# A change to a kernel

A Trainium2 kernel in raw Bass. Each change is traced through the code before it is run; then its result is given, and at the end why.

## The inputs

From the reference program:

~~~python
kernel_name = 'mk_dlrm_tower_d1_rec_r8_62ba59'
~~~

The reference program's inputs, by name, type and shape:

~~~text
dense_ctx: float32 [512, 16]
ids: int32 [512, 32]
tbl_0: float32 [1250, 16]
tbl_1: float32 [125000, 16]
tbl_2: float32 [125000, 16]
tbl_3: float32 [1000, 16]
tbl_4: float32 [1000, 16]
tbl_5: float32 [12500, 16]
tbl_6: float32 [12500, 16]
tbl_7: float32 [1250, 16]
tbl_8: float32 [12500, 16]
tbl_9: float32 [12500, 16]
tbl_10: float32 [12500, 16]
tbl_11: float32 [12500, 16]
tbl_12: float32 [12500, 16]
tbl_13: float32 [125000, 16]
tbl_14: float32 [12500, 16]
tbl_15: float32 [1250, 16]
tbl_16: float32 [125000, 16]
tbl_17: float32 [12500, 16]
tbl_18: float32 [1250, 16]
tbl_19: float32 [1250, 16]
tbl_20: float32 [1000, 16]
tbl_21: float32 [125000, 16]
tbl_22: float32 [125000, 16]
tbl_23: float32 [12500, 16]
tbl_24: float32 [1000, 16]
tbl_25: float32 [1250, 16]
tbl_26: float32 [1000, 16]
tbl_27: float32 [12500, 16]
tbl_28: float32 [1250, 16]
tbl_29: float32 [1000, 16]
tbl_30: float32 [1250, 16]
tbl_31: float32 [12500, 16]
W_top1: float32 [208, 512]
b_top1: float32 [512]
W_top2: float32 [512, 256]
b_top2: float32 [256]
W_top3: float32 [256, 1]
L0_rec_W0: float32 [32, 32, 64]
L0_rec_W1: float32 [32, 64, 64]
L0_rec_W2: float32 [32, 64, 64]
~~~

## The kernel

This version passes the check below.

~~~python
from contextlib import ExitStack
import numpy as np
import concourse.bass as bass
from concourse import mybir
F32 = mybir.dt.float32
BF16 = mybir.dt.bfloat16
I32 = mybir.dt.int32
ALU = mybir.AluOpType
ACT = mybir.ActivationFunctionType
AX_X = mybir.AxisListType.X
B, M, D, H = 512, 32, 16, 64
P = 128
CH = 512
PAIR = 2 * CH
S = PAIR // D
DC = D // 2
NP = B // S
NR = NP // 2
FH = M // 2
OUT1, OUT2, NCTX = 512, 256, 16
T1 = 5
FLAT = T1 - 1
T2 = M * H // P
PARTS = 3
DMA_TILES = (3, 4, 5, 6, 7, 8, 9, 10, 11, 12, 13, 14, 15)
KEPT_TILES = tuple(t for t in range(T2) if t not in DMA_TILES)
ORDER2 = (3, 4, 6, 0, 5, 7, 9, 1, 8, 10, 12, 2, 11, 13, 14, 15)
ORDER3 = DMA_TILES + KEPT_TILES
POOL_TILES = {("L2", 0): (5, 8, 11), ("L3", 0): (5, 8, 11, 14, 0),
              ("L2", 1): (5, 8, 11), ("L3", 1): (5, 8, 11, 14, 0)}
DVE_SLOTS = 6
POOL_SLOTS = 4
BC_SLOTS = 3
GATHERS_FIRST = 11
PAD_AT, TURN_AT, HI_AT, REST_AT, MID_AT, LO_AT, KEEP_AT = 1, 3, 4, 7, 8, 9, 9
WARM_UPS = (14, 9, 12)
WARM_FROM = 6
AHEAD = (12, 13, 14)
TOWER2_AT, TOWER3_AT = (4, 7), 11
ADD_AT = 8
SUM3_AT = 4
def fill_order():
    order = []
    for j in range(2):
        order += [("bc", j, t) for t in ORDER2 if t in KEPT_TILES]
        order += [("rep", j + 1, 0)] + [("shift", j + 1, t) for t in range(FLAT)]
    return order + [("none", 2, 0)] * (-len(order) % BC_SLOTS)
FILLS = fill_order()
REAL_FILLS = [x for x in FILLS if x[0] != "none"]
FIRST_FILLS = 1 + FLAT
COPIES = [x for x in FILLS if x[0] in ("bc", "rep")]
PRODUCTS = [(layer, j, t) for j in range(2) for layer, order in (("L2", ORDER2), ("L3", ORDER3)) for t in order]
DVE_PRODUCTS = [x for x in PRODUCTS if x[2] not in POOL_TILES[x[:2]]]
POOL_PRODUCTS = [x for x in PRODUCTS if x[2] in POOL_TILES[x[:2]]]
assert len(AHEAD) == BC_SLOTS
assert len(DVE_PRODUCTS) % DVE_SLOTS == 0 and len(POOL_PRODUCTS) % POOL_SLOTS == 0
assert all(("L2", j, ORDER2[-1]) in DVE_PRODUCTS and ("L3", j, ORDER3[-1]) in DVE_PRODUCTS for j in range(2))
assert all(x in DVE_PRODUCTS for x in PRODUCTS if x[0] == "L2" and x[2] in KEPT_TILES)
def interaction_tower(nc, ids, starts, table, sel, ident, w0a, w0b, w1, w2, ctx_t,
                      wt1, bt1, wt2, bt2, wt3, x_dram, out):
    with ExitStack() as ctx:
        def sb(name, shape, dt=F32):
            return ctx.enter_context(nc.sbuf_tensor(name, shape, dt))
        def sem(name):
            return ctx.enter_context(nc.semaphore(name))
        idx = sb("idx", [P, FH], I32)
        starts_sb = sb("starts_sb", [P, FH], I32)
        rows = sb("rows", [P, FH], I32)
        emb = sb("emb", [P, 2, FH, D])
        emb_pad = sb("emb_pad", [P, DC, 2 * M])
        sel_sb = sb("sel_sb", [PARTS * M, sel.shape[1]], BF16)
        id_sb = sb("id_sb", [P, S])
        x_hi = sb("x_hi", [2 * M, CH], BF16)
        x_mid = sb("x_mid", [2 * M, CH], BF16)
        x_lo = sb("x_lo", [2 * M, CH], BF16)
        x_rest = sb("x_rest", [2 * M, CH])
        xp = sb("xp", [PARTS * M, 2, PAIR], BF16)
        x_rep = sb("x_rep", [P, PAIR])
        first_rest = sb("first_rest", [2 * M, PAIR])
        x_all = sb("x_all", [2 * M, CH])
        x_swap = sb("x_swap", [2 * M, CH])
        x_bc = sb("x_bc", [P, T2, PAIR])
        xk1 = sb("xk1", [P, PAIR])
        xk2 = sb("xk2", [P, PAIR])
        z1 = sb("z1", [P, T1, PAIR])
        z = sb("z", [P, DVE_SLOTS, PAIR])
        zp = sb("zp", [P, POOL_SLOTS, PAIR])
        relu = sb("relu", [P, 2, CH])
        sums = sb("sums", [P, 3, B])
        w0_sb = sb("w0_sb", [P, T1, H])
        w0b_sb = sb("w0b_sb", [P, FLAT, H])
        w1_sb = sb("w1_sb", [P, T2, H])
        w2_sb = sb("w2_sb", [P, T2, H])
        wt1a_sb = sb("wt1a_sb", [P, OUT1])
        wt1b_sb = sb("wt1b_sb", [H + NCTX, OUT1])
        wt1c_sb = sb("wt1c_sb", [P, OUT1])
        wt2_sb = sb("wt2_sb", [P, OUT1 // P, OUT2])
        wt3_sb = sb("wt3_sb", [P, OUT2 // P])
        bt1_sb = sb("bt1_sb", [P, OUT1 // P])
        bt2_sb = sb("bt2_sb", [P, OUT2 // P])
        h_a = sb("h_a", [P, B])
        h_b = sb("h_b", [H + NCTX, B])
        h1 = z1[:, 0:2, :].rearrange("p a (c b) -> p (a c) b", b=B)
        h2 = z1[:, 2, :].rearrange("p (c b) -> p c b", b=B)
        upper = z1[0:H, 3:5, :].rearrange("p a (c b) -> p (a c) b", b=B)[:, 0:3, :]
        y_sb = z1[0:1, 4, B:2 * B]
        assert PARTS == 3 and PAIR == 2 * CH
        acc = ctx.enter_context(nc.psum_tensor("acc", [P, 2, CH], F32))
        bc = ctx.enter_context(nc.psum_tensor("bc", [P, BC_SLOTS, PAIR], F32))
        s_idx = sem("idx_loaded")
        s_zero = sem("padding_zeroed")
        s_rows = sem("rows_numbered")
        s_padded = sem("rows_padded")
        s_go = sem("gathers_may_start")
        s_nearly = sem("all_but_last_of_first_rows_gathered")
        s_gathered = sem("rows_gathered")
        s_const = sem("x_constants_loaded")
        s_w = sem("layer_weights_loaded")
        s_wt = sem("tower_weights_loaded")
        s_w0 = sem("w0_folded")
        s_first_turned = sem("first_pair_turned")
        s_first_hi = sem("first_pair_hi_split")
        s_first_rest = sem("first_pair_rest_left")
        s_first_mid = sem("first_pair_mid_split")
        s_first_lo = sem("first_pair_lo_split")
        s_turned = sem("rows_turned")
        s_hi = sem("hi_split")
        s_rest = sem("rest_left")
        s_mid = sem("mid_split")
        s_lo = sem("lo_split")
        s_xp = [sem(f"parts_in_place_{j}") for j in range(2)]
        s_fill = sem("psum_filled")
        s_copy = sem("replica_copied")
        s_all = sem("x_all_ready")
        s_swap = sem("x_swapped")
        s_dram = sem("x_in_dram")
        s_xd = {t: sem(f"replica_{t}_loaded") for t in DMA_TILES}
        s_z1 = sem("layer1_products")
        s_z = sem("products_by_vector")
        s_zp = sem("products_by_gpsimd")
        s_used = sem("vector_products_used")
        s_zp_used = sem("gpsimd_products_used")
        s_layer1 = sem("layer1_accumulated")
        s_xk = {n: sem(f"xk{n}_ready") for n in (1, 2)}
        s_relu = {n: sem(f"relu{n}_ready") for n in (1, 2, 3)}
        s_sum = sem("dims_summed")
        s_upper = sem("upper_moved")
        s_h = sem("tower_input_ready")
        s_m1 = sem("tower1_accumulated")
        s_h1 = sem("tower1_ready")
        s_m2 = sem("tower2_accumulated")
        s_h2 = sem("tower2_ready")
        s_m3 = sem("tower3_accumulated")
        s_y = sem("y_ready")
        s_out = sem("out_written")
        block = ctx.enter_context(nc.Block())
        def filled(r, kind, j, t=0):
            return FIRST_FILLS + r * len(REAL_FILLS) + REAL_FILLS.index((kind, j, t)) + 1
        def gathered(p):
            return 16 * (WARM_FROM + FH * p)
        def relu3_read(r, j):
            return pair(r, j) + 1
        def stored(p):
            return 16 * 2 * (p + 1)
        def swapped(p):
            return 16 * 4 * (p + 1)
        def copied(r, kind, j, t=0):
            return 1 + r * len(COPIES) + COPIES.index((kind, j, t)) + 1
        def product(r, layer, j, t):
            return r * len(DVE_PRODUCTS) + DVE_PRODUCTS.index((layer, j, t)) + 1
        def pool_product(r, layer, j, t):
            return r * len(POOL_PRODUCTS) + POOL_PRODUCTS.index((layer, j, t)) + 1
        def product1(r, j, t):
            return T1 * (2 * r + j) + t + 1
        def parts(r):
            return 16 * 2 * PARTS * (r + 1)
        def used(r, layer, j, t):
            return DVE_SLOTS + product(r, layer, j, t)
        def pair(r, j):
            return 2 * r + j + 1
        tower_parts = (slice(0, B - S), slice(B - S, B))
        first_three = bc[0:PARTS * M, FILLS.index(("shift", 2, 1)) % BC_SLOTS, :]
        def chunk(c):
            return slice(c * CH, (c + 1) * CH)
        def tower1_psum(n):
            return bc[:, n // 2, (n % 2) * B:(n % 2 + 1) * B]
        def fill_slot(kind, j, t=0):
            return FILLS.index((kind, j, t)) % BC_SLOTS
        def product_slot(layer, j, t):
            return DVE_PRODUCTS.index((layer, j, t)) % DVE_SLOTS
        def pool_slot(layer, j, t):
            return POOL_PRODUCTS.index((layer, j, t)) % POOL_SLOTS
        def wait_replica(eng, r, layer, j, t):
            if t in DMA_TILES:
                eng.wait_ge(s_xd[t], 16 * 2 * pair(r, j))
            else:
                eng.wait_ge(s_copy, copied(r, "bc", j, t))
        @block.sync
        def _(sp):
            def load_indices(p):
                for g in range(2):
                    sp.dma_start(idx[g * S:(g + 1) * S, :],
                                 ids.rearrange("(p s) (g f) -> p g s f", s=S, g=2)[p, g]).then_inc(s_idx, 16)
            def place_part(n, j):
                for c in range(2):
                    sp.dma_start(xp[n * M:(n + 1) * M, j, chunk(c)],
                                 (x_hi, x_mid, x_lo)[n][c * M:(c + 1) * M, :]).then_inc(s_xp[j], 16)
            load_indices(0)
            sp.dma_start(starts_sb[:], starts).then_inc(s_idx, 16)
            sp.dma_start(sel_sb[:], sel).then_inc(s_const, 16)
            for g in range(2):
                sp.dma_start(id_sb[g * S:(g + 1) * S, :], ident).then_inc(s_const, 16)
            sp.dma_start(w0_sb[:], w0a).then_inc(s_w, 16)
            sp.dma_start(w0b_sb[:], w0b).then_inc(s_w, 16)
            sp.dma_start(w1_sb[:], w1.rearrange("m h k -> (m h) k").rearrange("(t p) k -> p t k", p=P)
                         ).then_inc(s_w, 16)
            sp.dma_start(w2_sb[:], w2.rearrange("m h k -> (m h) k").rearrange("(t p) k -> p t k", p=P)
                         ).then_inc(s_w, 16)
            sp.dma_start(wt1a_sb[:], wt1[0:P, :]).then_inc(s_wt, 16)
            sp.dma_start(wt1b_sb[:], wt1[P:P + H + NCTX, :]).then_inc(s_wt, 16)
            for q in range(2):
                sp.dma_start(wt1c_sb[q * H:(q + 1) * H, :], wt1[P:P + H, :]).then_inc(s_wt, 16)
            sp.dma_start(wt2_sb[:], wt2.rearrange("(t p) n -> p t n", p=P)).then_inc(s_wt, 16)
            sp.dma_start(wt3_sb[:], wt3).then_inc(s_wt, 16)
            sp.dma_start(bt1_sb[:], bt1).then_inc(s_wt, 16)
            sp.dma_start(bt2_sb[:], bt2).then_inc(s_wt, 16)
            sp.dma_start(h_b[H:H + NCTX, :], ctx_t).then_inc(s_wt, 16)
            def store_x(p):
                sp.wait_ge(s_all, p + 1)
                for c in range(2):
                    sp.dma_start(x_dram[p, :, chunk(c)], x_all[c * M:(c + 1) * M, :]).then_inc(s_dram, 16)
            def swap_halves():
                for q in range(0, 2 * M, M):
                    for to, of in ((q, q + M // 2), (q + M // 2, q)):
                        sp.dma_start(x_swap[to:to + M // 2, :], x_all[of:of + M // 2, :]).then_inc(s_swap, 16)
            def load_replicas(p, t):
                for q in range(2):
                    row = x_dram[p, 2 * t + q:2 * t + q + 1, :]
                    sp.dma_start(x_bc[q * H:(q + 1) * H, t, :], row.to_broadcast([H, PAIR])
                                 ).then_inc(s_xd[t], 16)
            sp.wait_ge(s_rows, 1)
            load_indices(1)
            store_x(0)
            swap_halves()
            sp.wait_ge(s_dram, stored(0))
            for t in DMA_TILES:
                load_replicas(0, t)
            def pass_(r, j, load, more):
                p = 2 * r + j
                if load:
                    sp.wait_ge(s_rows, p + 2)
                    load_indices(p + 2)
                if not more:
                    return
                for n, s_part in enumerate((s_hi, s_mid, s_lo)):
                    sp.wait_ge(s_part, p + 1)
                    place_part(n, 1 - j)
                store_x(p + 1)
                sp.wait_ge(s_dram, stored(p + 1))
                swap_halves()
                for t in DMA_TILES:
                    if ("L3", j, t) in DVE_PRODUCTS:
                        sp.wait_ge(s_z, product(r, "L3", j, t))
                    else:
                        sp.wait_ge(s_zp, pool_product(r, "L3", j, t))
                    load_replicas(p + 1, t)
            with sp.Fori(0, NR - 1) as r:
                for j in range(2):
                    pass_(r, j, True, True)
            pass_(NR - 1, 0, False, True)
            sp.wait_ge(s_y, 2)
            sp.dma_start(out.rearrange("b n -> n b"), y_sb).then_inc(s_out, 16)
            sp.wait_ge(s_out, 16)
        @block.gpsimd
        def _(pool):
            def number_rows(p):
                pool.wait_ge(s_idx, 16 * (2 * p + 3))
                nc.gpsimd.tensor_tensor(rows[:], idx[:], starts_sb[:], ALU.add).then_inc(s_rows, 1)
            def gather(j, first, last, s_done=s_gathered):
                for f in range(first, last):
                    nc.gpsimd.indirect_dma_start(
                        emb[:, j, f, :], None, table,
                        bass.IndirectOffsetOnAxis(rows[:, f:f + 1], axis=0)).then_inc(s_done, 16)
            def multiply(r, layer, j):
                xk, s_ready = (xk1, s_xk[1]) if layer == "L2" else (xk2, s_xk[2])
                pool.wait_ge(s_ready, 4 * pair(r, j))
                for which, _, t in [x for x in POOL_PRODUCTS if x[:2] == (layer, j)]:
                    wait_replica(pool, r, layer, j, t)
                    pool.wait_ge(s_zp_used, pool_product(r, layer, j, t))
                    nc.gpsimd.tensor_tensor(zp[:, pool_slot(layer, j, t), :], x_bc[:, t, :], xk[:],
                                            ALU.mult).then_inc(s_zp, 1)
            def pass_(r, j, more):
                multiply(r, "L2", j)
                if more:
                    p = 2 * r + j + 2
                    pool.wait_ge(s_gathered, gathered(p - 1))
                    number_rows(p)
                    pool.wait_ge(s_padded, 2 * (p - 1))
                    pool.wait_ge(s_rows, p + 1)
                    nc.gpsimd.sem_inc(s_go, 1)
                    gather(j, 0, GATHERS_FIRST)
                multiply(r, "L3", j)
                if more:
                    gather(j, GATHERS_FIRST, FH)
            number_rows(0)
            pool.wait_ge(s_rows, 1)
            gather(0, 0, FH - WARM_FROM, s_nearly)
            gather(0, FH - WARM_FROM, FH)
            pool.wait_ge(s_gathered, gathered(0))
            pool.wait_ge(s_nearly, 16 * (FH - WARM_FROM))
            number_rows(1)
            pool.wait_ge(s_rows, 2)
            gather(1, 0, FH)
            with pool.Fori(0, NR - 1) as r:
                for j in range(2):
                    pass_(r, j, True)
            for j in range(2):
                pass_(NR - 1, j, False)
        @block.scalar
        def _(act):
            def copy_bc(r, j, t):
                act.wait_ge(s_z, product(r, "L2", j, t))
                nc.scalar.activation(x_bc[:, t, :], bc[:, fill_slot("bc", j, t), :], ACT.Copy).then_inc(s_copy, 1)
            def copy_rep(r, j):
                act.wait_ge(s_fill, filled(r, "rep", j))
                nc.scalar.activation(x_rep[:], bc[:, fill_slot("rep", j), :], ACT.Copy).then_inc(s_copy, 1)
            def pad(j):
                padded = emb_pad[:].rearrange("p d (c g f) -> p g d c f", c=2, g=2)
                for g in range(2):
                    nc.scalar.activation(padded[g * S:(g + 1) * S, g, :, :, :],
                                         emb[g * S:(g + 1) * S, j, :, :].rearrange("p f (c d) -> p d c f", c=2),
                                         ACT.Copy).then_inc(s_padded, 1)
            def split_hi(n, at):
                act.wait_ge(s_turned, n)
                nc.scalar.activation(x_hi[:], acc[0:2 * M, at, :], ACT.Copy).then_inc(s_hi, 1)
            def keep_x(at):
                nc.scalar.activation(x_all[:], acc[0:2 * M, at, :], ACT.Copy).then_inc(s_all, 1)
            def split_mid(n):
                act.wait_ge(s_rest, n)
                nc.scalar.activation(x_mid[:], x_rest[:], ACT.Copy).then_inc(s_mid, 1)
            def evacuate(layer, at):
                if layer < 3:
                    xk = (xk1, xk2)[layer - 1]
                    for c in range(2):
                        for half in range(2):
                            nc.scalar.activation(xk[half * H:(half + 1) * H, c * CH:(c + 1) * CH],
                                                 acc[c * H:(c + 1) * H, at, :], ACT.Relu).then_inc(s_xk[layer], 1)
                nc.scalar.activation(relu[:, at, :], acc[:, at, :], ACT.Relu).then_inc(s_relu[layer], 1)
            def move_upper(part):
                act.wait_ge(s_sum, 3 * NP - 2 + part)
                cols, layers = tower_parts[part], slice(0, 3 - part)
                nc.scalar.activation(upper[:, layers, cols], sums[H:P, layers, cols], ACT.Copy).then_inc(s_upper, 1)
            def tower1(part):
                cols = tower_parts[part]
                for n in range(OUT1 // P):
                    act.wait_ge(s_m1, (OUT1 // P) * part + n + 1)
                    nc.scalar.activation(h1[:, n, cols], tower1_psum(n)[:, cols], ACT.Relu,
                                         bias=bt1_sb[:, n:n + 1]).then_inc(s_h1, 1)
            def tower2_and_3(part):
                cols = tower_parts[part]
                for n in range(OUT2 // P):
                    act.wait_ge(s_m2, (OUT2 // P) * part + n + 1)
                    nc.scalar.activation(h2[:, n, cols], bc[:, 2, n * B:(n + 1) * B][:, cols], ACT.Relu,
                                         bias=bt2_sb[:, n:n + 1]).then_inc(s_h2, 1)
                act.wait_ge(s_m3, part + 1)
                nc.scalar.activation(y_sb[:, cols], acc[0:1, 0, cols], ACT.Copy).then_inc(s_y, 1)
            def pass_(r, j, more, last=False):
                for n, t in enumerate(ORDER2):
                    if t in KEPT_TILES:
                        copy_bc(r, j, t)
                    if last and n == 7:
                        move_upper(0)
                    if more and n == PAD_AT:
                        act.wait_ge(s_gathered, gathered(2 * r + j + 1))
                        pad(1 - j)
                    if more and n == HI_AT:
                        split_hi(pair(r, j), 1 - j)
                    if more and n == MID_AT:
                        split_mid(pair(r, j))
                    if more and n == KEEP_AT:
                        act.wait_ge(s_rest, pair(r, j))
                        act.wait_ge(s_dram, stored(2 * r + j))
                        act.wait_ge(s_swap, swapped(2 * r + j))
                        keep_x(1 - j)
                if more:
                    copy_rep(r, j + 1)
                act.wait_ge(s_used, used(r, "L2", j, ORDER2[-1]))
                evacuate(2, j)
                if more:
                    act.wait_ge(s_layer1, 2 * pair(r, j + 1))
                    evacuate(1, 1 - j)
                if last:
                    act.wait_ge(s_wt, 16 * 9)
                    tower1(0)
                    move_upper(1)
                    tower2_and_3(0)
                act.wait_ge(s_used, used(r, "L3", j, ORDER3[-1]))
                evacuate(3, j)
            nc.scalar.sem_inc(s_relu[3], 1)
            act.wait_ge(s_zero, 1)
            act.wait_ge(s_nearly, 16 * (FH - WARM_FROM))
            act.wait_ge(s_gathered, gathered(0))
            pad(0)
            for c in range(2):
                act.wait_ge(s_first_turned, c + 1)
                nc.scalar.activation(xp[0:PARTS * M, 0, chunk(c)], first_three[:, chunk(c)], ACT.Copy
                                     ).then_inc(s_first_hi, 1)
            for c in range(2):
                act.wait_ge(s_first_rest, c + 1)
                nc.scalar.activation(xp[0:2 * M, 0, chunk(c)], first_rest[:, chunk(c)], ACT.Copy
                                     ).then_inc(s_first_mid, 1)
            for c in range(2):
                kept = nc.scalar.activation(x_all[c * M:(c + 1) * M, :], first_three[0:M, chunk(c)], ACT.Copy)
            kept.then_inc(s_all, 1)
            copy_rep(-1, 2)
            act.wait_ge(s_layer1, 2)
            evacuate(1, 0)
            with act.Fori(0, NR - 1) as r:
                for j in range(2):
                    pass_(r, j, True)
            pass_(NR - 1, 0, True)
            pass_(NR - 1, 1, False, True)
            tower1(1)
            tower2_and_3(1)
        @block.vector
        def _(dve):
            def subtract_hi(n, at):
                dve.wait_ge(s_hi, n)
                nc.vector.tensor_tensor(x_rest[:], acc[0:2 * M, at, :], x_hi[:], ALU.subtract).then_inc(s_rest, 1)
            def split_lo(n):
                dve.wait_ge(s_mid, n)
                nc.vector.tensor_tensor(x_lo[:], x_rest[:], x_mid[:], ALU.subtract).then_inc(s_lo, 1)
            def sum_dims(layer, n, j, p):
                dve.wait_ge(s_relu[layer], n)
                nc.vector.tensor_reduce(sums[:, layer - 1, bass.ts(p, S)],
                                        relu[:, j, :].rearrange("p (d b) -> p b d", b=S),
                                        AX_X, ALU.add).then_inc(s_sum, 1)
            def multiply1(r, j):
                dve.wait_ge(s_copy, copied(r, "rep", j))
                for t in range(FLAT):
                    dve.wait_ge(s_fill, filled(r, "shift", j, t))
                    nc.vector.tensor_tensor(z1[:, t, :], bc[:, fill_slot("shift", j, t), :], x_rep[:],
                                            ALU.mult).then_inc(s_z1, 1)
                dve.wait_ge(s_all, 2 * r + j + 1)
                dve.wait_ge(s_swap, swapped(2 * r + j))
                nc.vector.tensor_tensor(z1[0:2 * M, FLAT, 0:CH], x_all[:], x_swap[:], ALU.mult).then_inc(s_z1, 1)
            def multiply(r, layer, j, t):
                dve.wait_ge(s_used, product(r, layer, j, t))
                out_z = z[:, product_slot(layer, j, t), :]
                if layer == "L2" and t in KEPT_TILES:
                    dve.wait_ge(s_fill, filled(r, "bc", j, t))
                    x = bc[:, fill_slot("bc", j, t), :]
                else:
                    wait_replica(dve, r, layer, j, t)
                    x = x_bc[:, t, :]
                nc.vector.tensor_tensor(out_z, x, (xk1 if layer == "L2" else xk2)[:], ALU.mult).then_inc(s_z, 1)
            def add_chunks(part):
                dve.wait_ge(s_upper, part + 1)
                dve.wait_ge(s_sum, 3 * NP - 2 + part)
                cols = tower_parts[part]
                for n, dst in list(enumerate((h_a[0:H, cols], h_a[H:P, cols], h_b[0:H, cols])))[:3 - part]:
                    nc.vector.tensor_tensor(dst, sums[0:H, n, cols], upper[:, n, cols], ALU.add).then_inc(s_h, 1)
            def layer2(r, j, steps, turn=False):
                if 0 in steps:
                    dve.wait_ge(s_xk[1], 4 * pair(r, j))
                for n in steps:
                    if ("L2", j, ORDER2[n]) in DVE_PRODUCTS:
                        multiply(r, "L2", j, ORDER2[n])
                    if turn and n == REST_AT:
                        subtract_hi(pair(r, j), 1 - j)
                    if turn and n == LO_AT:
                        split_lo(pair(r, j))
            def layers1_and_3(r, j, more):
                if more:
                    multiply1(r, j + 1)
                dve.wait_ge(s_xk[2], 4 * pair(r, j))
                for n, t in enumerate(ORDER3):
                    if ("L3", j, t) in DVE_PRODUCTS:
                        multiply(r, "L3", j, t)
                    if n == 1:
                        sum_dims(2, pair(r, j), j, 2 * r + j)
                    if more and n == 4:
                        sum_dims(1, pair(r, j + 1), 1 - j, 2 * r + j + 1)
                    if not more and n == ADD_AT:
                        add_chunks(1)
            def round_(r, more):
                layer2(r, 0, range(SUM3_AT + 1, T2), True)
                layers1_and_3(r, 0, True)
                layer2(r, 1, range(SUM3_AT + 1))
                sum_dims(3, relu3_read(r, 0), 0, 2 * r)
                layer2(r, 1, range(SUM3_AT + 1, T2), more)
                if not more:
                    add_chunks(0)
                layers1_and_3(r, 1, more)
                if more:
                    layer2(r + 1, 0, range(SUM3_AT + 1))
                sum_dims(3, relu3_read(r, 1), 1, 2 * r + 1)
            nc.vector.memset(emb_pad[:], 0.0).then_inc(s_zero, 1)
            dve.wait_ge(s_w, 16 * 4)
            for q, rows, t in ((M, M, 0), (2 * M, 2 * M, 0), (0, M, 1)):
                w, wb = w0_sb[q:q + rows, t:FLAT, :], w0b_sb[q:q + rows, t:, :]
                nc.vector.tensor_tensor(w, w, wb, ALU.add).then_inc(s_w0, 1)
            for c in range(2):
                dve.wait_ge(s_first_hi, c + 1)
                nc.vector.tensor_tensor(first_rest[:, chunk(c)], first_three[0:2 * M, chunk(c)],
                                        xp[0:2 * M, 0, chunk(c)], ALU.subtract).then_inc(s_first_rest, 1)
            for c in range(2):
                dve.wait_ge(s_first_mid, c + 1)
                nc.vector.tensor_tensor(xp[0:M, 0, chunk(c)], first_rest[0:M, chunk(c)],
                                        xp[0:M, 0, chunk(c)], ALU.subtract).then_inc(s_first_lo, 1)
            multiply1(-1, 2)
            layer2(0, 0, range(SUM3_AT + 1))
            sum_dims(1, 1, 0, 0)
            with dve.Fori(0, NR - 1) as r:
                round_(r, True)
            round_(NR - 1, False)
        @block.tensor
        def _(pe):
            def keep_warm(times, unused):
                for _ in range(times):
                    nc.tensor.matmul(unused, sel_sb[:, 0:P], sel_sb[:, 0:CH], start=True, stop=True)
            def turn_first_pair():
                pe.wait_ge(s_padded, 2)
                for c in range(2):
                    for dd, part in np.ndindex(DC, PARTS):
                        q = c * DC + dd
                        mm = nc.tensor.matmul(first_three[part * M:(part + 1) * M, q * S:(q + 1) * S],
                                              emb_pad[:, dd, c * M:(c + 1) * M], id_sb[:], start=True, stop=True)
                    mm.then_inc(s_first_turned, 1)
            def turn(p, at):
                pe.wait_ge(s_padded, 2 * (p + 1))
                for dd in range(DC):
                    mm = nc.tensor.matmul(acc[0:2 * M, at, dd * S:(dd + 1) * S], emb_pad[:, dd, :],
                                          id_sb[:], start=True, stop=True)
                mm.then_inc(s_turned, 1)
            def replicate(slot, kind, j, t):
                n = {"rep": 0, "shift": 1 + t, "bc": 1 + FLAT + t}[kind]
                for c in range(2):
                    mm = nc.tensor.matmul(bc[:, slot, c * CH:(c + 1) * CH], sel_sb[:, n * P:(n + 1) * P],
                                          xp[:, j % 2, c * CH:(c + 1) * CH], start=True, stop=True)
                mm.then_inc(s_fill, 1)
            def fill(r, n):
                if FILLS[n % len(FILLS)][0] == "none":
                    return
                before = n - BC_SLOTS
                if FILLS[before][0] == "none":
                    before -= BC_SLOTS
                kind, j, t = FILLS[before]
                if kind in ("bc", "rep"):
                    pe.wait_ge(s_copy, copied(r, kind, j, t))
                if kind == "shift":
                    pe.wait_ge(s_z1, product1(r, j, t))
                kind, j, t = FILLS[n % len(FILLS)]
                if kind == "rep":
                    pe.wait_ge(s_xp[j % 2], parts(r))
                replicate(n % BC_SLOTS, kind, j, t)
            def fill_after(r, kind, j, t, more):
                n = FILLS.index((kind, j, t)) + BC_SLOTS
                if more or n < FILLS.index(("rep", 2, 0)):
                    fill(r, n)
            def accumulate(zt, w, at, first, last):
                for c in range(2):
                    mm = nc.tensor.matmul(acc[c * H:(c + 1) * H, at, :], w, zt[:, chunk(c)],
                                          start=first, stop=last)
                return mm
            def accumulate_flat(j):
                for c in range(2):
                    rows = slice(c * M, (c + 1) * M)
                    nc.tensor.matmul(acc[c * H:(c + 1) * H, j % 2, :], w0_sb[rows, FLAT, :],
                                     z1[rows, FLAT, 0:CH], start=False, stop=True).then_inc(s_layer1, 1)
            def layer23(r, layer, j, t, n):
                w = (w1_sb if layer == "L2" else w2_sb)[:, t, :]
                if (layer, j, t) in DVE_PRODUCTS:
                    pe.wait_ge(s_z, product(r, layer, j, t))
                    zt, s_done = z[:, product_slot(layer, j, t), :], s_used
                else:
                    pe.wait_ge(s_zp, pool_product(r, layer, j, t))
                    zt, s_done = zp[:, pool_slot(layer, j, t), :], s_zp_used
                accumulate(zt, w, j, n == 0, n == T2 - 1).then_inc(s_done, 1)
            def layer1(r, j, more):
                fill_after(r, "rep", j, 0, more)
                for t in range(FLAT):
                    pe.wait_ge(s_z1, product1(r, j, t))
                    accumulate(z1[:, t, :], w0_sb[:, t, :], j % 2, t == 0, False)
                    fill_after(r, "shift", j, t, more)
                pe.wait_ge(s_z1, product1(r, j, FLAT))
                accumulate_flat(j)
                if j == 2:
                    for n, (kind, _, _) in enumerate(FILLS):
                        if kind == "none":
                            fill(r, n + BC_SLOTS)
            def tower1(part):
                cols = tower_parts[part]
                below = slice(H if part else 0, H + NCTX)
                pe.wait_ge(s_h, 3 + 2 * part)
                for n in range(OUT1 // P):
                    dst = tower1_psum(n)[:, cols]
                    nc.tensor.matmul(dst, wt1a_sb[:, n * P:(n + 1) * P], h_a[:, cols], start=True, stop=False)
                    mm = nc.tensor.matmul(dst, wt1b_sb[below, n * P:(n + 1) * P], h_b[below, cols], start=False,
                                          stop=(part == 0))
                    if part == 0:
                        mm.then_inc(s_m1, 1)
            def tower1_last_pair():
                cols = tower_parts[1]
                pe.wait_ge(s_sum, 3 * NP)
                for n in range(OUT1 // P):
                    nc.tensor.matmul(tower1_psum(n)[:, cols], wt1c_sb[:, n * P:(n + 1) * P], sums[:, 2, cols],
                                     start=False, stop=True).then_inc(s_m1, 1)
            def tower2(part, n):
                cols = tower_parts[part]
                for c in range(OUT1 // P):
                    pe.wait_ge(s_h1, (OUT1 // P) * part + c + 1)
                    mm = nc.tensor.matmul(bc[:, 2, n * B:(n + 1) * B][:, cols], wt2_sb[:, c, n * P:(n + 1) * P],
                                          h1[:, c, cols], start=(c == 0), stop=(c == OUT1 // P - 1))
                mm.then_inc(s_m2, 1)
            def tower3(part):
                cols = tower_parts[part]
                for c in range(OUT2 // P):
                    pe.wait_ge(s_h2, (OUT2 // P) * part + c + 1)
                    mm = nc.tensor.matmul(acc[0:1, 0, cols], wt3_sb[:, c:c + 1], h2[:, c, cols],
                                          start=(c == 0), stop=(c == OUT2 // P - 1))
                mm.then_inc(s_m3, 1)
            def pass_(r, j, more, last=False):
                pe.wait_ge(s_relu[1], pair(r, j))
                for n, t in enumerate(ORDER2):
                    layer23(r, "L2", j, t, n)
                    if t in KEPT_TILES and FILLS[FILLS.index(("bc", j, t)) + BC_SLOTS][0] == "bc":
                        fill_after(r, "bc", j, t, more)
                    if n in AHEAD and (more or j == 0):
                        fill(r, FILLS.index(("rep", j + 1, 0)) + AHEAD.index(n))
                    if not last and n == TURN_AT:
                        pe.wait_ge(s_relu[3], relu3_read(r, j - 1))
                        turn(2 * r + j + 1, 1 - j)
                if not last:
                    pe.wait_ge(s_all, 2 * r + j + 2)
                    layer1(r, j + 1, more)
                if last:
                    pe.wait_ge(s_wt, 16 * 9)
                    pe.wait_ge(s_copy, copied(r, "bc", j, KEPT_TILES[-1]))
                    tower1(0)
                pe.wait_ge(s_relu[2], pair(r, j))
                for n, t in enumerate(ORDER3):
                    layer23(r, "L3", j, t, n)
                    if last and n in TOWER2_AT:
                        tower2(0, TOWER2_AT.index(n))
                    if last and n == TOWER3_AT:
                        tower3(0)
            pe.wait_ge(s_const, 16 * 3)
            pe.wait_ge(s_nearly, 16 * (FH - WARM_FROM))
            keep_warm(WARM_UPS[0], bc[:, 0, 0:CH])
            turn_first_pair()
            keep_warm(WARM_UPS[1], bc[:, 0, 0:CH])
            pe.wait_ge(s_first_lo, 2)
            for n, (kind, j, t) in enumerate(FILLS):
                if (kind, j) == ("rep", 2) or (kind, j) == ("shift", 2) and t < BC_SLOTS - 1:
                    if (kind, t) == ("shift", 1):
                        pe.wait_ge(s_all, 1)
                    mm = replicate(n % BC_SLOTS, kind, j, t)
            pe.wait_ge(s_w, 16 * 4)
            pe.wait_ge(s_w0, 3)
            nc.tensor.sem_inc(s_used, DVE_SLOTS)
            nc.tensor.sem_inc(s_zp_used, POOL_SLOTS)
            layer1(-1, 2, True)
            keep_warm(WARM_UPS[2], acc[:, 1, :])
            with pe.Fori(0, NR - 1) as r:
                for j in range(2):
                    pass_(r, j, True)
            pass_(NR - 1, 0, False)
            pass_(NR - 1, 1, False, True)
            tower1(1)
            tower1_last_pair()
            for n in range(OUT2 // P):
                tower2(1, n)
            tower3(1)
def selections():
    q = np.arange(P)
    rows = [q % M]
    rows += [(q % M + 4 * t + q // M) % M for t in range(FLAT)]
    rows += [2 * t + q // H for t in range(T2)]
    return np.concatenate([(np.arange(PARTS * M)[:, None] % M == r[None, :]) for r in rows], axis=1)
def kernel(**inputs):
    import ml_dtypes
    import concourse.bacc as bacc
    from concourse.bass_utils import run_bass_kernel_spmd
    nc = bacc.Bacc("TRN2", target_bir_lowering=False, num_devices=1)
    arrays = {}
    def give(name, a):
        a = np.ascontiguousarray(a)
        arrays[name] = a
        return nc.dram_tensor(name, a.shape, mybir.dt.from_np(a.dtype), kind="ExternalInput").ap()
    w0 = np.asarray(inputs["L0_rec_W0"])
    m = np.arange(M)
    shift = np.arange(M // 2 + 1)[:, None]
    direct = w0[m[None, :], (m[None, :] + shift) % M]
    mirror = w0[(m[None, :] + shift) % M, m[None, :]]
    tiled = [a[:16].reshape(4, P, H).transpose(1, 0, 2) for a in (direct, mirror)]
    last = direct[M // 2, np.arange(P) % M][:, None, :]
    starts = np.cumsum([0] + [inputs[f"tbl_{f}"].shape[0] for f in range(M - 1)]).astype(np.int32)
    args = [
        give("ids_dram", inputs["ids"]),
        give("starts_dram", np.repeat(starts.reshape(2, FH), S, axis=0)),
        give("table_dram", np.concatenate([inputs[f"tbl_{f}"] for f in range(M)], axis=0)),
        give("sel_dram", selections().astype(ml_dtypes.bfloat16)),
        give("ident_dram", np.eye(S, dtype=np.float32)),
        give("w0a_dram", np.concatenate([tiled[0], last], axis=1)),
        give("w0b_dram", tiled[1]),
        give("w1_dram", inputs["L0_rec_W1"]),
        give("w2_dram", inputs["L0_rec_W2"]),
        give("ctx_dram", np.asarray(inputs["dense_ctx"]).T),
        give("wt1_dram", inputs["W_top1"]),
        give("bt1_dram", np.asarray(inputs["b_top1"]).reshape(OUT1 // P, P).T),
        give("wt2_dram", inputs["W_top2"]),
        give("bt2_dram", np.asarray(inputs["b_top2"]).reshape(OUT2 // P, P).T),
        give("wt3_dram", np.asarray(inputs["W_top3"]).reshape(OUT2 // P, P).T),
    ]
    out = nc.dram_tensor("out_dram", (B, 1), F32, kind="ExternalOutput").ap()
    x_dram = nc.dram_tensor("x_dram", (NP, M, PAIR), F32).ap()
    interaction_tower(nc, *args, x_dram, out)
    return run_bass_kernel_spmd(nc, [arrays], core_ids=[0]).results[0]["out_dram"]
~~~

## The check

Each version is built for the chip and then run in the instruction-level simulator with its race detector on. The run must end, and the outputs must be finite and agree with the reference within bounds. A version can fail by a data race, a semaphore race, a deadlock, NaN or inf, wrong values, a read of memory that it has not written, or a refusal by the build. The simulator fills memory that was never written with NaN and refuses most reads of bytes that still belong to an earlier tile.

## Change 1, to the kernel above

~~~diff
--- before.py
+++ after.py
@@ -33,8 +33,8 @@
 BC_SLOTS = 3
 GATHERS_FIRST = 11
 PAD_AT, TURN_AT, HI_AT, REST_AT, MID_AT, LO_AT, KEEP_AT = 1, 3, 4, 7, 8, 9, 9
-WARM_UPS = (14, 9, 12)
-WARM_FROM = 6
+WARM_UPS = (19, 9, 12)
+WARM_FROM = 8
 AHEAD = (12, 13, 14)
 TOWER2_AT, TOWER3_AT = (4, 7), 11
 ADD_AT = 8
@@ -398,6 +398,7 @@
                 evacuate(3, j)
             nc.scalar.sem_inc(s_relu[3], 1)
             act.wait_ge(s_zero, 1)
+            nc.scalar.activation(x_rep[:, 0:2 * M], emb_pad[:, 0, :], ACT.Copy)
             act.wait_ge(s_nearly, 16 * (FH - WARM_FROM))
             act.wait_ge(s_gathered, gathered(0))
             pad(0)
~~~

### Trace

1. The diff, hunk by hunk.
- Hunk 1a: `WARM_UPS[0]` goes from 14 to 19. It touches the first `keep_warm` on TensorE, `sel_sb`, and `bc[:, 0, 0:CH]`.
- Hunk 1b: `WARM_FROM` goes from 6 to 8. It touches `gathered(p)`, `s_nearly`, `s_gathered` and the split of the first gathers, with FH = 16.
- Hunk 2: a new ScalarE Copy reads `emb_pad[:, 0, :]` and writes `x_rep[:, 0:2 * M]`. It has no `then_inc` and sits after `act.wait_ge(s_zero, 1)`.

2. Warm-ups. `keep_warm(WARM_UPS[0], bc[:, 0, 0:CH])` runs after `pe.wait_ge(s_const, 16 * 3)`, which covers `sel_sb`. The five extra matmuls have the same operands, `start=True, stop=True`, and the same 512 fp32 columns, one bank of slot 0. They increment nothing. `first_three` is slot `FILLS.index(("shift", 2, 1)) % 3`. FILLS holds 3 bc + 5 entries per j, so ("rep", 2, 0) is index 11 and ("shift", 2, 1) is index 13, slot 1. Slot 0 is first read by another engine only behind `s_fill`. The Trainium skill, "PSUM — Partial Sum Buffer", states that matmuls start and complete in program order, so the later `replicate` lands after them.

3. Do the gather counts still match? `gather(0, 0, FH - WARM_FROM, s_nearly)` now issues 8 DMAs, giving `s_nearly` 128. All three waits use `16 * (FH - WARM_FROM)` = 128, the full count. `gather(0, 8, 16)` gives `s_gathered` 128, and `gathered(0)` = 16·8 = 128. Pair 1 adds 16 DMAs: 384, and `gathered(1)` = 16·24 = 384. Middle: `gathered(4)` = 16·72 = 1152. With NP = 8 the last pair is p = 7: 16·(8 + 112) = 1920, equal to 128 + 7·256. ScalarE's last wait is r = 3, j = 0, `gathered(7)` = 1920, which is reached.

4. Can later gathers fill an earlier threshold? `gather(1, 0, FH)` is issued after `pool.wait_ge(s_gathered, gathered(0))`, and in `pass_` the gathers of p follow `pool.wait_ge(s_gathered, gathered(p - 1))`. Every threshold is a complete batch before the next batch starts. All f from 0 to 15 are still gathered once.

5. The new operands. `emb_pad` is [128, 8, 64], so `emb_pad[:, 0, :]` is [128, 64] fp32; `x_rep[:, 0:64]` is [128, 64] fp32. Both are SBUF, in bounds, and legal for ScalarE. The bytes read are written by `nc.vector.memset(emb_pad[:], 0.0).then_inc(s_zero, 1)`, and the wait on `s_zero` directly precedes the copy. Nothing unwritten is read.

6. Who touches `x_rep` next? `copy_rep(-1, 2)` overwrites all 1024 columns on ScalarE, after `act.wait_ge(s_fill, filled(-1, "rep", 2))`; with 16 real fills that is 5 − 16 + 11 + 1 = 1. VectorE reads it after `dve.wait_ge(s_copy, copied(-1, "rep", 2))` = 1 − 8 + 7 + 1 = 1. Values are unchanged provided the new write lands before `copy_rep`.

7. Which line orders the new copy against its neighbours? The copy carries no increment, so no wait names it. Two conflicts follow on the same engine. First, `pad(0)` writes `padded[g * S:(g + 1) * S, g, ...]`: in d = 0, partitions 0–63 get columns 0–15 and 32–47, and partitions 64–127 get columns 16–31 and 48–63. The new copy reads those bytes: a write after a read. The only waits between are on `s_nearly` and `s_gathered`, raised by DMAs that do not depend on the copy. Second, the write after write on `x_rep`: `s_fill` = 1 descends from `pad(0)` through `s_padded`, then `s_first_turned`, `s_first_hi`, `s_first_rest`, `s_first_mid` and `s_first_lo`. That chain starts at ScalarE instructions issued later than the copy.

8. Does the queue close them? The Trainium skill, "PSUM — Partial Sum Buffer", states that the ScalarE queue is strict FIFO. The same-engine hazard that the Trainium skill measures, in "VectorE: DVE Perf Modes", is a read after a write, where the writer's last columns are still stale; neither pair here is of that kind. In the first pair, the earlier instruction reads its input while it streams, and `pad(0)` enters the FIFO behind it and behind two waits. Whatever it read is discarded in step 6. In the second pair, seven later ScalarE instructions and several cross-engine round trips lie between the two writes. On completion order for ScalarE the Trainium skill does not say more than FIFO, so the first pair rests on queue order alone.

9. Weighing. The counts of steps 3 and 4 match exactly, so no deadlock or semaphore race is expected. The warm-ups and the new copy leave the result unchanged. The riskiest new access is the read of `emb_pad[:, 0, :]`: `act.wait_ge(s_zero, 1)` closes it against the memset, and ScalarE's FIFO places it before `pad(0)`. The remaining possibility is a data race reported on that same-engine write after read. The forecast is a pass.

Verdict before the run: it passes the check (chance of passing: 66 in 100).

### Result

The version failed with a data race.

~~~text
RaceCondition: Single-core race (core 0)
WRITE(emb_pad) without proper synchronization with prior op READ(emb_pad) which is Activation instruction #1, but this WRITE is only synchronized with Activation instructions through #0.
Prior Instruction I-1013 : ACT Activation wait:S[padding_zeroed]>=1 out=[dt.float32@x_rep_set:[[1024, 128], [1, 64]]] in=[dt.float32@emb_pad_set:[[512, 128], [1, 64]], 0, 1, 0] func=ActivationFunctionType.Copy 
Current Instruction I-1016 : ACT Activation wait:S[rows_gathered]>=128 out=[dt.float32@emb_pad_set:[[512, 64], [32, 16], [1, 16]]] in=[dt.float32@emb_set:[[512, 64], [1, 8], [8, 2], [16, 16]], 0, 1, 0] func=ActivationFunctionType.Copy  update:S[rows_padded]++1
~~~

## Trying a fix

Step 7 names it: I-1013, Activation instruction #1, is the new Copy reading `emb_pad`; I-1016 is the first write of `pad(0)`, synchronized only through #0. The Copy needs a completion count, awaited by ScalarE before `pad(0)`; this also orders its `x_rep` write before `copy_rep`.

~~~diff
--- before.py
+++ after.py
@@ -399,5 +399,6 @@
             nc.scalar.sem_inc(s_relu[3], 1)
             act.wait_ge(s_zero, 1)
-            nc.scalar.activation(x_rep[:, 0:2 * M], emb_pad[:, 0, :], ACT.Copy)
+            nc.scalar.activation(x_rep[:, 0:2 * M], emb_pad[:, 0, :], ACT.Copy).then_inc(s_zero, 1)
+            act.wait_ge(s_zero, 2)
             act.wait_ge(s_nearly, 16 * (FH - WARM_FROM))
             act.wait_ge(s_gathered, gathered(0))
~~~

The Copy raises `s_zero` from 1 to 2 at completion, after its own wait for 1, and no other line uses that semaphore. The wait for 2 therefore orders the Copy's read before `pad(0)` and its write before `copy_rep`. It depends only on the memset and the Copy, so no cycle arises. The gather totals of 128, 384 and 1920 still match. A second hidden fault is the remaining, small risk. Chance of passing: 95 in 100.

The patched version passed the check.

The run confirms that counting the Copy on `s_zero` and waiting for 2 removes the reported race and that the check finds no other fault behind it; the patched version was not run on a chip. The patch cures the fault and keeps all of the change. It gives up only the freedom of `pad(0)` to start before the Copy completes. The `WARM_UPS` and `WARM_FROM` edits were not tested alone.

## Why change 1 failed

The deciding rule shows in the message: off TensorE, queue order on one engine does not order a compute instruction's write after an earlier compute instruction's read for the checker; a completion count must be awaited or the engine explicitly drained. In the original kernel the only access to `emb_pad` before `pad(0)` was the memset, covered by `act.wait_ge(s_zero, 1)`.

By the code, only the checker objects: `copy_rep(-1, 2)` overwrites the copied values before VectorE reads `x_rep` (not run on a chip).

The trace in hindsight. Step 8 went wrong in what it drew from "`pad(0)` enters the FIFO behind it and behind two waits". It took issue order for proof that the read ends before the write, and it let a discarded result stand in for an order that the check demands. Step 9 ranked the race as a mere possibility, although the order is missing on every schedule: the copy had no `then_inc`, and both waits are raised by DMAs.

Step 8 also miscounted: eight ScalarE activations, not seven, lie between the two writes of `x_rep` (two each for `pad`, hi, mid and `kept`). The counts of steps 2, 3, 4 and 6 hold.

The second pair, the two writes of `x_rep`, was likely closed already by the chain from `s_padded` to `s_fill`, since it descends from later ScalarE instructions; no run tested that alone. In the patched version the wait for 2 orders it as well.

To carry over. When a raw Bass change adds a filler instruction, check whether a later instruction on the same engine writes bytes that the filler reads, or reads or writes bytes that the filler writes. Off TensorE, if no semaphore wait between them descends from the filler or from a later instruction of that engine, and no explicit drain of that engine lies between them, expect the race detector to object, even when the filler's result is discarded.
